# A change to a kernel

A Trainium2 kernel in Tile. Each change is traced through the code before it is run; then its result is given, and at the end why.

## The inputs

The reference program's inputs, by name, type and shape:

~~~text
L0_attn_x_seq: float32 [4, 1024, 128]
L0_attn_Wq: float32 [128, 128]
L0_attn_bq: float32 [128]
L0_attn_Wk: float32 [128, 128]
L0_attn_bk: float32 [128]
L0_attn_Wv: float32 [128, 128]
L0_attn_bv: float32 [128]
L0_attn_gamma: float32 []
L0_ffn_w_router: float32 [8, 128]
L0_ffn_w1: float32 [8, 128, 176]
L0_ffn_w2: float32 [8, 176, 128]
L0_ffn_w3: float32 [8, 128, 176]
L0_c: float32 [4, 128]
L0_wmod: float32 [128, 768]
L1_attn_Wq: float32 [4, 128, 128]
L1_attn_bq: float32 [4, 128]
L1_attn_Wk: float32 [4, 128, 128]
L1_attn_bk: float32 [4, 128]
L1_attn_Wv: float32 [4, 128, 128]
L1_attn_bv: float32 [4, 128]
L1_attn_Wo: float32 [4, 128, 128]
L1_attn_bo: float32 [4, 128]
L1_attn_W1: float32 [4, 128, 512]
L1_attn_b1: float32 [4, 512]
L1_attn_W2: float32 [4, 512, 128]
L1_attn_b2: float32 [4, 128]
L1_attn_g1: float32 [4, 128]
L1_attn_be1: float32 [4, 128]
L1_attn_g2: float32 [4, 128]
L1_attn_be2: float32 [4, 128]
L1_attn_gf: float32 [128]
L1_attn_bef: float32 [128]
L1_ffn_Wr: float32 [128, 8]
L1_ffn_br: float32 [8]
L1_ffn_W1: float32 [8, 128, 256]
L1_ffn_b1: float32 [8, 256]
L1_ffn_W2: float32 [8, 256, 128]
L1_ffn_b2: float32 [8, 128]
L1_c: float32 [4, 128]
L1_wmod: float32 [128, 768]
L2_attn_W_write: float32 [128, 128]
L2_attn_W_read: float32 [128, 128]
L2_attn_W_beta: float32 [1, 128]
L2_attn_decay: float32 [1]
L2_ffn_Wr: float32 [128, 8]
L2_ffn_br: float32 [8]
L2_ffn_W1: float32 [8, 128, 512]
L2_ffn_b1: float32 [8, 512]
L2_ffn_W2: float32 [8, 512, 128]
L2_ffn_b2: float32 [8, 128]
L2_c: float32 [4, 128]
L2_wmod: float32 [128, 768]
L3_attn_Wq: float32 [128, 128]
L3_attn_bq: float32 [128]
L3_attn_Wk: float32 [128, 128]
L3_attn_bk: float32 [128]
L3_attn_Wv: float32 [128, 128]
L3_attn_bv: float32 [128]
L3_attn_Wa: float32 [1, 128]
L3_attn_ba: float32 [1]
L3_attn_Wb: float32 [1, 128]
L3_attn_bb: float32 [1]
L3_attn_Wg: float32 [128, 128]
L3_attn_bg: float32 [128]
L3_attn_Wo: float32 [128, 128]
L3_attn_bo: float32 [128]
L3_ffn_Wp1: float32 [128, 128]
L3_ffn_bp1: float32 [128]
L3_ffn_Wp2: float32 [128, 8]
L3_ffn_bp2: float32 [8]
L3_ffn_W1: float32 [8, 128, 256]
L3_ffn_b1: float32 [8, 256]
L3_ffn_W2: float32 [8, 256, 128]
L3_ffn_b2: float32 [8, 128]
L3_ffn_Wo: float32 [128, 128]
L3_ffn_bo: float32 [128]
L3_c: float32 [4, 128]
L3_wmod: float32 [128, 768]
~~~

## The kernel

This version passes the check below. Parts that the changes do not touch are left out, as marked.

~~~python
from contextlib import ExitStack
import numpy as np
import concourse.bass as bass
import concourse.tile as tile
from concourse import mybir
from concourse._compat import with_exitstack
F32 = mybir.dt.float32
I32 = mybir.dt.int32
AF = mybir.ActivationFunctionType
ALU = mybir.AluOpType
AX = mybir.AxisListType
P = 128
B = 4
T = 1024
NS = T // P
NT = B * T
NC = NT // 512
NTL = NT // P
E = 8
L0H = 176
L0J = E * L0H // P
L1L = 4
BIG = 3.0e38
def _layout(spec):
    at, n = {}, 0
    for name, width in spec:
        at[name] = (n, n + width)
        n += width
    return at, n
_CONST, _CONST_N = _layout(
    [("ident", P), ("mu", P), ("sl", P), ("lvl", 7 * P), ("e_ji", P), ("e_ij", P), ("row1", P),
     ("n128", 1), ("p1", 1), ("pidx", 1), ("iota8", E), ("rank8", E),
     ("hm", 4), ("hsel", 16), ("bm", P), ("vm", 4 * P)]
)
_COLS_SPEC = [(f"c{i}", B) for i in range(4)] + [("l0_bq", 1), ("l0_bk", 1)]
# ... lines 36 to 40 left out
_COLS, _COLS_N = _layout(_COLS_SPEC)
_ROWS, _ROWS_N = _layout(
# ... lines 43 to 59 left out
def _constants():
    i = np.arange(P)
    out = np.zeros((P, _CONST_N), np.float32)
    def put(name, a):
        lo, hi = _CONST[name]
        out[:, lo:hi] = np.asarray(a, np.float32).reshape(P, hi - lo)
    row, col = i[:, None], i[None, :]
    put("ident", row == col)
    put("mu", row <= col)
    put("sl", col < row)
    lvl = []
# ... lines 71 to 88 left out
    def __init__(self, kind, tile_):
        self.kind, self.t, self.free_at = kind, tile_, 0.0
class Flow:
    LATENCY = 0.12
    TABLE = 1.3
    SLACK = 0.1
    def __init__(self):
        self.clock = dict.fromkeys(("PE", "DVE", "ACT", "POOL", "SP"), 0.0)
        self.free, self.marks, self.table = {}, {}, None
    def stock(self, kind, tiles):
        self.free[kind] = [Buf(kind, t) for t in tiles]
    def give(self, *bufs):
        for b in bufs:
            b.free_at = self.at
            self.free[b.kind].append(b)
    def mark(self, key, later=0.0):
        self.marks[key] = self.at + later
    def _start(self, chain):
        want = chain["want"]
        if want is None:
            return chain["t"]
        what, arg = want
# ... lines 111 to 123 left out
    def run(self, chains):
        live = [{"gen": g, "t": 0.0, "want": None, "rank": 0.0, "no": i} for i, g in enumerate(chains)]
        while live:
            ready, asked = [], set()
            for c in sorted(live, key=lambda c: (c["rank"], c["no"])):
                if c["want"] is not None and c["want"][0] == "take":
                    kind = c["want"][1][0]
                    if kind in asked:
                        continue
                    asked.add(kind)
                s = self._start(c)
                if s is not None:
                    ready.append((s, c))
            assert ready, [c["want"] for c in live]
            first = min(s for s, _ in ready)
            at, c = next((s, c) for s, c in ready if s <= first + self.SLACK)
            got = None
            if c["want"] is None or c["want"][0] == "rank":
                self.at = c["t"]
            elif c["want"][0] == "spawn":
                self.at = c["t"]
                live.append({"gen": c["want"][1], "t": c["t"], "want": None, "rank": c["rank"], "no": c["no"]})
            elif c["want"][0] == "run":
                end = c["t"]
                table, costs = c["want"][1]
                if table and table != self.table:
                    self.table = table
                    self.clock["ACT"] += self.TABLE
                for e, cost in costs.items():
                    self.clock[e] = max(self.clock[e], c["t"]) + cost
                    end = max(end, self.clock[e])
                c["t"] = self.at = end + self.LATENCY
            elif c["want"][0] == "wait":
                c["t"] = self.at = at
            else:
                kind, n = c["want"][1]
                self.free[kind].sort(key=lambda b: b.free_at)
                got = [self.free[kind].pop(0) for _ in range(n)]
                c["t"] = self.at = at
            try:
                c["want"] = c["gen"].send(got)
                if c["want"][0] == "rank":
                    c["rank"] = c["want"][1]
            except StopIteration:
                live.remove(c)
def run(table=None, **engines):
    return ("run", (table, engines))
def take(kind, n=1):
    return ("take", (kind, n))
def one(kind):
    (b,) = yield take(kind)
    return b
def rank(r):
    return ("rank", r)
def spawn(chain):
    return ("spawn", chain)
def wait(key):
    return ("wait", key)
def mm_len(n, m=P):
    return max(n, m) * 0.00167 + 0.01
def dve_len(n):
    return 0.16 + 0.00104 * n
def act_len(n):
    return 0.25 + 0.00083 * n
def pool_len(n):
    return 0.2 + 0.0021 * n
TR_LEN = 0.11
@with_exitstack
def adaln_stack_kernel(ctx: ExitStack, tc: tile.TileContext, a):
    nc = tc.nc
    V, S, G, PE = nc.vector, nc.scalar, nc.gpsimd, nc.tensor
    cp = ctx.enter_context(tc.tile_pool(name="const", bufs=1))
    dram = ctx.enter_context(tc.tile_pool(name="dram", bufs=1, space=bass.MemoryType.DRAM))
    lnp = ctx.enter_context(tc.tile_pool(name="norm", bufs=2))
    sm = ctx.enter_context(tc.tile_pool(name="small", bufs=2))
    psp = ctx.enter_context(tc.tile_pool(name="psum", bufs=6, space=bass.MemoryType.PSUM))
    acp = ctx.enter_context(tc.tile_pool(name="pacc", bufs=2, space=bass.MemoryType.PSUM))
    uid = [0]
    wk = None
    def new(pool, shape, tag, dt=F32, **kw):
        uid[0] += 1
        return pool.tile(shape, dt, tag=tag, name=f"{tag}_{uid[0]}", **kw)
    def work(tag, shape=(P, 512), **kw):
        return new(wk, list(shape), tag, **kw)
    def norm_tile(tag):
        return new(lnp, [P, 512], tag)
    def once(tag, shape, **kw):
        return new(wk, list(shape), tag, bufs=1, **kw)
    def small(tag, shape):
        return new(sm, list(shape), tag)
    def ps(shape=(P, 512)):
        t = new(psp, [P, 512], "ps")
        n = int(np.prod(shape[1:]))
        v = t[: shape[0], :n]
        if len(shape) == 3:
            v = v.rearrange("p (a b) -> p a b", a=shape[1])
        return v
    def acc():
        return new(acp, [P, 512], "acc")
    def mm(out, lhsT, rhs, start=True, stop=True):
        PE.matmul(out, lhsT, rhs, start=start, stop=stop)
    def rep(ap, n):
        return ap.unsqueeze(1).to_broadcast([ap.shape[0], n, ap.shape[1]])
    def spread(ap, n):
        return ap.unsqueeze(2).to_broadcast([ap.shape[0], ap.shape[1], n])
    def v4(t):
        return t.rearrange("p (a b) -> p a b", b=P)
    x = cp.tile([P, NT], F32, name="x")
    h = cp.tile([P, NT], F32, name="h")
    cst = cp.tile([P, _CONST_N], F32, name="cst")
    cols = cp.tile([P, _COLS_N], F32, name="cols")
    rows = cp.tile([P, _ROWS_N], F32, name="rows")
# ... lines 236 to 238 left out
    def K(name):
        lo, hi = _CONST[name]
        return cst[:, lo:hi]
    def C(name, k=0):
        lo, _ = _COLS[name]
        return cols[:, lo + k : lo + k + 1]
    def R(name):
        lo, hi = _ROWS[name]
        return rows[:, lo:hi]
    ident, mu, sl = K("ident"), K("mu"), K("sl")
    ones = cp.tile([P, P], F32, name="ones")
    V.memset(ones, 1.0)
    mean_w = cp.tile([P, P], F32, name="mean_w")
    V.memset(mean_w, 1.0 / P)
    eps5 = cp.tile([P, 1], F32, name="eps5")
    V.memset(eps5, 1e-5)
    mhalf = cp.tile([P, 4], F32, name="mhalf")
    G.memset(mhalf, -0.5)
    def steps(t):
        return t.rearrange("p (b n i) -> p b n i", b=B, n=NS)
    x4, h4 = steps(x), steps(h)
    def chunk(t, c):
        return t[:, c * 512 : (c + 1) * 512]
# ... lines 262 to 264 left out
    def load_weights(i, pool):
        n = (_W0["w2"][1], _W1_N, _W2_N, _W3_N)[i]
        t = new(pool, [P, n], f"w{i}", bufs=1)
        for lo in range(0, n, 2048):
            hi = min(lo + 2048, n)
            nc.sync.dma_start(t[:, lo:hi], a[f"w{i}"][:, lo:hi])
        wts[i] = t
    def W(i, name, k=None, width=P):
        lo, hi = (_W0, _W1, _W2, _W3)[i][name]
        return wts[i][:, lo:hi] if k is None else wts[i][:, lo + k * width : lo + (k + 1) * width]
    late = ExitStack()
    late.__enter__()
    wp1 = late.enter_context(tc.tile_pool(name="weights1", bufs=1))
    early = ExitStack()
    early.__enter__()
    wp0 = early.enter_context(tc.tile_pool(name="weights0", bufs=1))
    load_weights(0, wp0)
    mods = []
    with tc.tile_pool(name="modp", bufs=2) as mp:
        for i in range(4):
# ... lines 285 to 292 left out
            md = cp.tile([P, 6, B], F32, name=f"mod{i}")
# ... lines 294 to 309 left out
    def bcast(col4, tiles=4):
        out = ps((P, tiles, P))
        for t in range(tiles):
            mm(out[:, t, :], col4[:, t : t + 1].to_broadcast([P, P]), ident)
        return out
    def colsum(sq, weight):
        out = ps((P, 4))
        for t in range(4):
            mm(out[:, t : t + 1], sq[:, t, :], weight[:, 0:1])
        return out
# ... lines 320 to 328 left out
        S.activation(sd, var, AF.Sqrt, bias=eps5)
# ... lines 330 to 341 left out
    def mod_col(i, k, b):
        return mods[i][:, k, b : b + 1]
    def ln_step(i, n):
        layernorm(x4[:, :, n, :], h4[:, :, n, :], [(mod_col(i, 1, b), mod_col(i, 0, b)) for b in range(B)])
    def ln_chunk(i, c):
        b = c // 2
        layernorm(v4(chunk(x, c)), v4(chunk(h, c)), [(mod_col(i, 4, b), mod_col(i, 3, b))])
    def add_gated_step(i, n, val):
        for b in range(B):
            V.scalar_tensor_tensor(x4[:, b, n, :], val[:, b, :], mod_col(i, 2, b), x4[:, b, n, :], ALU.mult, ALU.add)
    def add_gated_chunk(i, c, val):
        V.scalar_tensor_tensor(chunk(x, c), val, mod_col(i, 5, c // 2), chunk(x, c), ALU.mult, ALU.add)
# ... lines 354 to 366 left out
    def flow():
        return Flow()
    def banks():
        return [ps() for _ in range(6)] + [acc() for _ in range(2)]
    def stock(fl, kind, n, shape=(P, B, P), dt=F32):
        fl.stock(kind, [new(wk, list(shape), f"{kind}{i}", bufs=1, dt=dt) for i in range(n)])
    def norm_stock(fl, n):
        fl.stock("xt", [v4(norm_tile(("ln_xc", "ln_sq", "ln_xn")[i % 3])) for i in range(n)])
        for kind, shape in (("st", (P, 4, 6)), ("mv", (P, 4, 2)), ("ve", (P, 4)), ("rs", (P, 4))):
            stock(fl, kind, 2, shape)
    def flat(t):
        return t.rearrange("p a b -> p (a b)")
    def norm(fl, src, dst, affine):
# ... lines 380 to 382 left out
        yield run(PE=4 * TR_LEN)
# ... lines 384 to 386 left out
        yield run(ACT=act_len(512))
        S.copy(xt, p)
        fl.give(pb)
        st, mv = (yield from one("st")), (yield from one("mv"))
        ve, rs = (yield from one("ve")), (yield from one("rs"))
        yield run(DVE=4 * dve_len(P) + 5 * 0.16)
# ... lines 393 to 397 left out
        yield run(POOL=1.0)
        G.tensor_tensor(rs.t, ve.t, mhalf, ALU.pow)
        yield run(DVE=4 * dve_len(P))
# ... lines 401 to 407 left out
        yield run(PE=4 * TR_LEN)
# ... lines 409 to 419 left out
    def first_max(v, m, oh, r):
        n = v.shape[1]
        V.tensor_reduce(m, v, AX.X, ALU.max)
        V.tensor_tensor(oh, v, spread(m, E), ALU.is_equal)
        V.tensor_tensor(oh, oh, rep(K("rank8"), n), ALU.mult)
        V.tensor_reduce(r, oh, AX.X, ALU.max)
        V.tensor_tensor(oh, oh, spread(r, E), ALU.is_equal)
    def route_stock(fl):
        stock(fl, "rt", 2, (P, 4, B * E))
        stock(fl, "rm", 2, (P, 3, B))
        stock(fl, "gt", 2, (E, 512))
        fl.stock("gd", [dram.tile([E, 512], F32, name=f"gd{uid[0]}_{i}") for i in range(3)])
        uid[0] += 1
    def normalise(p, s):
        V.tensor_reduce(s, p, AX.X, ALU.add)
        V.reciprocal(s, s)
        V.tensor_tensor(p, p, spread(s, E), ALU.mult)
    def route(fl, n, wr, bias):
# ... lines 438 to 442 left out
        yield run(PE=4 * mm_len(E))
        for b in range(B):
            mm(lg[:, b, :], h4[:, b, n, :], wr)
        yield run(DVE=0.5)
        if bias is not None:
            V.tensor_tensor(p, lg, rep(bias, B), ALU.add)
            lg = p
        V.tensor_reduce(m, lg, AX.X, ALU.max)
        V.tensor_tensor(p if bias is None else rest, lg, spread(m, E), ALU.subtract)
        fl.give(pb)
        if bias is None:
            yield run("exp", ACT=0.3)
            S.activation(p, p, AF.Exp)
# ... lines 456 to 477 left out
        yield run(PE=4 * TR_LEN)
# ... lines 479 to 481 left out
        yield run(ACT=act_len(512))
        S.copy(gt.t, pb.t[:E, :])
        fl.give(pb)
        yield run(SP=0.2)
# ... lines 486 to 488 left out
    def l0():
# ... lines 490 to 509 left out
        V.tensor_copy(dw, pw[:, P - 1 : P])
        V.tensor_tensor(pw[:, :P], pw[:, :P], mu, ALU.mult)
        dec, grow, g128 = pw[:, :P], pw[:, P : 2 * P], pw[:, 2 * P :]
        fl = flow()
        psum = banks()
        fl.stock("ps", psum[:7])
        fl.stock("po", psum[7:])
        norm_stock(fl, 3)
        route_stock(fl)
        fl.stock("o", [v4(norm_tile(tag)) for tag in ("ln_xc", "ln_sq", "ln_xn")])
        for kind, n in (("q", 2), ("k", 1), ("kd", 2), ("at", 2), ("qs", 2)):
            stock(fl, kind, n)
        stock(fl, "va", 2, (P, B, P + 1))
# ... lines 523 to 529 left out
        def affine(k):
            return [(mod_col(0, k + 1, b), mod_col(0, k, b)) for b in range(B)]
        def prep(w):
            for n in range(w, NS, 2):
                yield rank(n - 2)
                yield from norm(fl, x4[:, :, n, :], h4[:, :, n, :], affine(0))
                yield from prep_step(n)
        def prep_step(n):
            hn = h4[:, :, n, :]
            qb, kb = (yield from one("q")), (yield from one("k"))
            for o, nm in ((qb, "q"), (kb, "k")):
                pb = yield from one("ps")
                yield run(PE=mm_len(512))
                mm(v4(pb.t), W(0, "w" + nm), hn)
                yield run(ACT=act_len(512))
                S.activation(o.t, v4(pb.t), AF.Relu, bias=C("l0_b" + nm))
                fl.give(pb)
            va, kd = (yield from one("va")), (yield from one("kd"))
            pv, pk = yield take("ps", 2)
            yield run(PE=4 * mm_len(P) + 4 * TR_LEN)
            for b in range(B):
                mm(v4(pv.t)[:, b, :], h4[:, b, n, :], W(0, "wkv", 1))
            for b in range(B):
                PE.transpose(v4(pk.t)[:, b, :], kb.t[:, b, :], ident)
            yield run(DVE=dve_len(512), ACT=act_len(512))
            V.tensor_tensor(va.t[:, :, :P], v4(pv.t), rep(R("l0_bv"), B), ALU.add)
            S.activation(kd.t, v4(pk.t), AF.Copy, scale=dw)
            fl.give(pv, pk)
            at = yield from one("at")
            pb = yield from one("ps")
            yield run(PE=4 * mm_len(P))
            for b in range(B):
                mm(v4(pb.t)[:, b, :], kb.t[:, b, :], qb.t[:, b, :])
            yield run(DVE=dve_len(512))
            V.tensor_tensor(at.t, v4(pb.t), rep(dec, B), ALU.mult)
            fl.give(pb, kb)
            qs = None
            if n:
                qs = yield from one("qs")
                yield run(POOL=pool_len(512))
                G.tensor_tensor(qs.t, qb.t, rep(grow, B), ALU.mult)
            fl.give(qb)
            ready[n] = va, kd, at, qs
            fl.mark(("prep", n))
        def halves_of(pbs):
            return [pb.t[:, : 2 * (P + 1)].rearrange("p (a b) -> p a b", a=2) for pb in pbs]
        def state():
            for n in range(NS - 1):
                yield rank(n - 2)
                yield wait(("prep", n))
                va, kd, _, _ = ready[n]
                s = yield from one("s")
                pbs = yield take("ps", 2)
                yield run(PE=4 * mm_len(P + 1))
                for b in range(B):
                    mm(halves_of(pbs)[b // 2][:, b % 2, :], kd.t[:, b, :], va.t[:, b, :])
                yield run(DVE=2 * dve_len(2 * P + 2))
                for i, p in enumerate(halves_of(pbs)):
                    b2 = slice(2 * i, 2 * i + 2)
                    if n:
                        V.scalar_tensor_tensor(s.t[:, b2, :], states[n - 1].t[:, b2, :], g128, p, ALU.mult, ALU.add)
                    else:
                        V.tensor_copy(s.t[:, b2, :], p)
                fl.give(*pbs)
                states[n] = s
                fl.mark(("s", n))
        def attn():
            for n in range(NS):
                yield rank(n - 1)
                yield wait(("prep", n))
                va, kd, at, qs = ready.pop(n)
                if n:
                    yield wait(("s", n - 1))
                s = states[n - 1]
                o = yield from one("o")
                pbs = yield take("ps", 2)
                yield run(PE=(8 if n else 4) * mm_len(P + 1))
                for b in range(B):
                    p = halves_of(pbs)[b // 2][:, b % 2, :]
                    mm(p, at.t[:, b, :], va.t[:, b, :], True, n == 0)
                    if n:
                        mm(p, qs.t[:, b, :], s.t[:, b, :], False, True)
                rds = yield take("rd", 2)
                yield run(DVE=0.7)
                for rd, p in zip(rds, halves_of(pbs)):
                    V.tensor_scalar(rd.t, p[:, :, P], 1e-6, None, ALU.add)
                    V.reciprocal(rd.t, rd.t)
                yield run(ACT=4 * act_len(P))
                for b in range(B):
                    p = halves_of(pbs)[b // 2][:, b % 2, :P]
                    S.activation(o.t[:, b, :], p, AF.Copy, scale=rds[b // 2].t[:, b % 2 : b % 2 + 1])
                fl.give(*pbs, *rds, at)
                if n:
                    fl.give(qs)
                if n < NS - 1:
                    yield wait(("s", n))
                fl.give(va, kd)
                if n:
                    fl.give(s)
                pb = yield from one("ps")
                yield run(PE=4 * TR_LEN)
                for b in range(B):
                    PE.transpose(v4(pb.t)[:, b, :], o.t[:, b, :], ident)
                fl.give(o)
                yield run(DVE=4 * dve_len(P))
                add_gated_step(0, n, v4(pb.t))
                fl.give(pb)
                fl.mark(("x", n))
        def router():
            for n in range(NS):
                yield rank(n)
                yield wait(("x", n))
                yield from norm(fl, x4[:, :, n, :], h4[:, :, n, :], affine(3))
                gt, gd = yield from route(fl, n, W(0, "wr"), None)
                fl.give(gt)
                routed[n] = gd
                fl.mark(("routed", n))
        def gate_loads():
            for n in range(NS):
                yield rank(n)
                yield wait(("gates", n))
                yield wait(("routed", n))
                gd = routed.pop(n)
                for j in range(L0J):
                    g = yield from one("gate")
                    lo = j * P
                    cuts = [lo] + [e * L0H for e in range(E + 1) if lo < e * L0H < lo + P] + [lo + P]
                    yield run(SP=0.2 * len(cuts))
                    for c0, c1 in zip(cuts, cuts[1:]):
                        e = c0 // L0H
                        nc.sync.dma_start(g.t[c0 - lo : c1 - lo, :], gd.t[e, :].partition_broadcast(c1 - c0))
                    gates[n, j] = g
                    fl.mark(("gate", n, j), 3.0)
                fl.give(gd)
        def experts(w, ways):
            for i in range(w, NS * L0J, ways):
                n, j = divmod(i, L0J)
                yield rank(n + 4 + j / L0J)
                yield wait(("gate", n, j))
                hn = h4[:, :, n, :]
                u = yield from one("fu")
                pa, pb = yield take("ps", 2)
                yield run(PE=2 * mm_len(512))
                mm(v4(pa.t), W(0, "w1", j), hn)
                mm(v4(pb.t), W(0, "w3", j), hn)
                yield run("silu", ACT=act_len(512))
                S.activation(u.t, pa.t, AF.Silu)
                yield run(DVE=dve_len(512))
                V.tensor_tensor(u.t, u.t, pb.t, ALU.mult)
                fl.give(pa, pb)
                g = gates.pop((n, j))
                yield run(POOL=pool_len(512))
                G.tensor_tensor(u.t, u.t, g.t, ALU.mult)
                fl.give(g)
                if n not in pos:
                    pos[n] = None
                    pos[n] = [(yield from one("po")), 0]
                    fl.mark(("po", n))
                yield wait(("po", n))
                yield run(PE=mm_len(512))
                po, k = pos[n]
                mm(po.t, W(0, "w2", j), u.t, k == 0, k == L0J - 1)
                pos[n][1] += 1
                fl.give(u)
                if k == L0J - 1:
                    yield run(DVE=4 * dve_len(P))
                    for b in range(B):
                        V.scalar_tensor_tensor(
                            x4[:, b, n, :], v4(po.t)[:, b, :], mod_col(0, 5, b), x4[:, b, n, :], ALU.mult, ALU.add
                        )
                    fl.give(po)
        fl.run([state(), attn(), prep(0), prep(1), router(), gate_loads()] + [experts(w, 4) for w in range(4)])
    def l1_attn():
        y4 = h4
        fl = flow()
        for kind, n in (("q", 3), ("k", 3), ("kt", 2), ("v", 2), ("rb", 2), ("fe", 2), ("tmp", 2), ("rde", 1),
                        ("at", 8), ("y1", 2), ("fu", 3)):
            stock(fl, kind, n)
        psum = banks()
        fl.stock("ps", psum[:3])
        fl.stock("acc", psum[3:4])
        fl.stock("sp", psum[4:])
        norm_stock(fl, 3)
        fl.stock("z", [v4(norm_tile(tag)) for tag in ("ln_xc", "ln_sq", "ln_xn")])
        stock(fl, "qx", 2, (P, 4, B, P))
        stock(fl, "vz", 2, (P, B, 544))
        stock(fl, "rd", 2, (P, B, 16))
        for b in fl.free["vz"]:
            G.memset(b.t, 0.0)
        kv, ks = once("kv", (P, B, P)), once("ks", (P, B))
        ahead, behind = -3, 1
        def first():
            for n in range(NS):
                yield rank(n + ahead)
                yield from norm(fl, x4[:, :, n, :], y4[:, :, n, :], [(mod_col(1, 1, b), mod_col(1, 0, b)) for b in range(B)])
                fl.mark(("y", 0, n))
        def prep(which):
            for l in range(L1L):
                for n in range(which, NS, 2):
                    yield rank(l * NS + n + ahead)
                    yield wait(("y", l, n))
                    yield from prep_step(l, n)
        def prep_step(l, n):
            yn = y4[:, :, n, :]
            qb, kb = (yield from one("q")), (yield from one("k"))
            es = yield take("fe", 2)
            for e, o, nm in zip(es, (qb, kb), "qk"):
                pb = yield from one("ps")
                yield run(PE=mm_len(512))
                mm(v4(pb.t), W(1, "w" + nm, l), yn)
                yield run(DVE=dve_len(512), ACT=act_len(512))
                V.tensor_scalar(flat(e.t), pb.t, C(f"l1_b{nm}{l}"), 0.0, ALU.add, ALU.min)
                S.activation(flat(o.t), pb.t, AF.Relu, bias=C(f"l1_b{nm}{l}"))
                fl.give(pb)
            vb = yield from one("v")
            vp = yield from one("ps")
            yield run(PE=4 * mm_len(P))
            for b in range(B):
                mm(v4(vp.t)[:, b, :], y4[:, b, n, :], W(1, "wv", l))
            yield run("exp", ACT=2 * act_len(512))
            for e in es:
                S.activation(e.t, e.t, AF.Exp)
            yield run(POOL=2 * pool_len(512))
            for e, o in zip(es, (qb, kb)):
                G.tensor_tensor(o.t, o.t, e.t, ALU.add)
            fl.give(*es)
            q, k = qb.t, kb.t
            lo = _ROWS["l1_bv"][0] + l * P
            yield run(DVE=dve_len(512))
            V.tensor_tensor(vb.t, v4(vp.t), rep(rows[:, lo : lo + P], B), ALU.add)
            fl.give(vp)
            kt = yield from one("kt")
            kp = yield from one("ps")
            yield run(PE=4 * TR_LEN)
            for b in range(B):
                PE.transpose(v4(kp.t)[:, b, :], k[:, b, :], ident)
            yield run(ACT=act_len(512))
            S.copy(kt.t, v4(kp.t))
            fl.give(kp)
            if n or l:
                yield wait(("ks", l, n - 1) if n else ("ks", l - 1, NS - 1))
            qc = yield from one("tmp")
            cb = yield from one("ps")
            cum = v4(cb.t)
            yield run(PE=4 * mm_len(P))
            for b in range(B):
                mm(cum[:, b, :], kt.t[:, b, :], mu)
            if n:
                yield run(DVE=4 * dve_len(P) + 0.15)
                for b in range(B):
                    V.scalar_tensor_tensor(
                        qc.t[:, b, :], cum[:, b, :], ks[:, b : b + 1], q[:, b, :], ALU.add, ALU.mult
                    )
                V.tensor_tensor(ks, ks, cum[:, :, P - 1], ALU.add)
            else:
                yield run(DVE=dve_len(512) + 0.15)
                V.tensor_tensor(qc.t, cum, q, ALU.mult)
                V.tensor_copy(ks, cum[:, :, P - 1])
            fl.mark(("ks", l, n))
            fl.give(cb)
            rd = yield from one("rd")
            db = yield from one("ps")
            den = db.t[:, : B * 16].rearrange("p (a b) -> p a b", a=B)
            yield run(PE=4 * mm_len(16))
            for b in range(B):
                mm(den[:, b, :], qc.t[:, b, :], K("hsel"))
            fl.give(qc)
            yield run(DVE=0.8)
            V.tensor_scalar(rd.t, den, 1e-6, None, ALU.add)
            V.reciprocal(rd.t, rd.t)
            fl.give(db)
            rde = yield from one("rde")
            yield run(POOL=0.6)
            G.tensor_copy(rde.t.rearrange("p b (h e) -> p (b h) e", e=8), spread(rd.t.rearrange("p b h -> p (b h)"), 8))
            fl.give(rd)
            rb = yield from one("rb")
            rp = yield from one("ps")
            yield run(PE=4 * TR_LEN)
            for b in range(B):
                PE.transpose(v4(rp.t)[:, b, :], rde.t[:, b, :], ident)
            fl.give(rde)
            yield run(ACT=act_len(512))
            S.copy(rb.t, v4(rp.t))
            fl.give(rp)
            qx, vz = (yield from one("qx")), (yield from one("vz"))
            yield run(ACT=4 * act_len(512), POOL=4 * 0.45)
            for s in range(4):
                S.activation(qx.t[:, s, :, :], q, AF.Copy, scale=K("hm")[:, s : s + 1])
            for b in range(B):
                to = vz.t[:, b, :].rearrange("p (j r) -> p j r", r=136)[:, :, :P]
                G.tensor_copy(
                    to.rearrange("p j (g s) -> p j g s", s=32)[:, :, :, :8],
                    vb.t[:, b, :].rearrange("p (g j e) -> p j g e", g=4, j=4),
                )
            ready[l, n] = (qb, kb, kt, vb, rb, qx, vz)
            fl.mark(("prep", l, n))
        ready = {}
        ats, nums = {}, {}
        every = [(l, n) for l in range(L1L) for n in range(NS)]
        def scores():
            for l, n in every:
                yield rank(l * NS + n)
                yield wait(("prep", l, n))
                k, qx = ready[l, n][1].t, ready[l, n][5].t
                for b in range(B):
                    sps = yield take("sp", 4)
                    yield run(PE=mm_len(512) + 0.2)
                    for d in (2, 3, 1, 0):
                        g = slice(32 * d, 32 * d + 32)
                        mm(v4(sps[d].t), k[g, b, :], qx[g, :, b, :])
                    ats[l, n, b] = [sps, None, None]
                    fl.mark(("scores", l, n, b))
        def mask_dve():
            for l, n in every:
                yield rank(l * NS + n)
                for b in range(B):
                    yield wait(("scores", l, n, b))
                    sps = ats[l, n, b][0]
                    at3 = yield take("at", 3)
                    yield run(DVE=3 * dve_len(512))
                    for d in range(3):
                        V.tensor_tensor(at3[d].t, v4(sps[d].t), rep(mu, 4), ALU.mult)
                    fl.give(*sps[:3])
                    ats[l, n, b][1] = at3
                    fl.mark(("dve", l, n, b))
        def mask_act():
            for l, n in every:
                yield rank(l * NS + n)
                for b in range(B):
                    yield wait(("scores", l, n, b))
                    sp = ats[l, n, b][0][3]
                    a = yield from one("at")
                    yield run(ACT=act_len(512))
                    S.copy(a.t, v4(sp.t))
                    fl.give(sp)
                    yield run(POOL=pool_len(512))
                    G.tensor_tensor(a.t, a.t, rep(mu, 4), ALU.mult)
                    ats[l, n, b][2] = a
                    fl.mark(("act", l, n, b))
        def state():
            for l, n in every:
                yield rank(l * NS + n)
                yield wait(("prep", l, n))
                _, _, kt, vb, _, _, _ = ready[l, n]
                if n < NS - 1:
                    if n:
                        t = yield from one("tmp")
                    kp = yield from one("ps")
                    yield run(PE=4 * mm_len(P))
                    for b in range(B):
                        mm(v4(kp.t)[:, b, :], kt.t[:, b, :], vb.t[:, b, :])
                    if n:
                        yield run(DVE=dve_len(512))
                        V.tensor_tensor(t.t, v4(kp.t), rep(K("bm"), B), ALU.mult)
                        fl.give(kp)
                        yield wait(("inter", l, n))
                        yield run(POOL=pool_len(512))
                        G.tensor_tensor(kv, kv, t.t, ALU.add)
                        fl.give(t)
                    else:
                        if l:
                            yield wait(("inter", l - 1, NS - 1))
                        yield run(DVE=dve_len(512))
                        V.tensor_tensor(kv, v4(kp.t), rep(K("bm"), B), ALU.mult)
                        fl.give(kp)
                fl.give(kt, vb)
                fl.mark(("kv", l, n))
        def values():
            for l, n in every:
                yield rank(l * NS + n)
                nb = yield from one("acc")
                num = v4(nb.t)
                yield wait(("prep", l, n))
                if n:
                    yield wait(("kv", l, n - 1))
                    q = ready[l, n][0].t
                    yield run(PE=4 * mm_len(P))
                    for b in range(B):
                        PE.matmul(
                            num[:, b, :], kv[:, b, :], q[:, b, :], start=b == 0, stop=False, skip_group_check=True
                        )
                    fl.mark(("inter", l, n))
                for b in range(B):
                    yield wait(("dve", l, n, b))
                    yield wait(("act", l, n, b))
                    _, at3, a = ats.pop((l, n, b))
                    at4 = at3 + [a]
                    vz = ready[l, n][6].t
                    yield run(PE=4 * mm_len(P) + 0.3)
                    for s in range(4):
                        for d in (3, 2, 1, 0):
                            g = slice(32 * d, 32 * d + 32)
                            PE.matmul(
                                num[g, b, :], vz[:, b, s * P + 32 * d : s * P + 32 * d + 32], at4[d].t[:, s, :],
                                start=n == 0 and s == 0 and b == 0, stop=s == 3, skip_group_check=True,
                            )
                    fl.give(*at4)
                nums[l, n] = nb
                fl.mark(("num", l, n))
        def attn_out():
            for l, n in every:
                yield rank(l * NS + n)
                yield wait(("num", l, n))
                nb = nums.pop((l, n))
                qb, kb, kt, vb, rb, qx, vz = ready.pop((l, n))
                at = yield from one("tmp")
                yield run(DVE=dve_len(512))
                V.tensor_tensor(at.t, v4(nb.t), rb.t, ALU.mult)
                fl.give(nb, qb, kb, rb, qx, vz)
                z = yield from one("z")
                pb = yield from one("ps")
                yield run(PE=mm_len(512))
                mm(v4(pb.t), W(1, "wo", l), at.t)
                fl.give(at)
                yield run(DVE=dve_len(512))
                V.scalar_tensor_tensor(z.t, v4(pb.t), C(f"l1_bo{l}"), y4[:, :, n, :], ALU.add, ALU.add)
                fl.give(pb)
                ready["z", l, n] = z
                fl.mark(("z", l, n))
        def tail(which):
            for l in range(L1L):
                for n in range(which, NS, 2):
                    yield rank(l * NS + n + behind)
                    yield wait(("z", l, n))
                    yield from tail_step(l, n, ready.pop(("z", l, n)))
        def tail_step(l, n, z):
            y1 = yield from one("y1")
            yield from norm(fl, z.t, y1.t, [(C(f"l1_g1{l}"), C(f"l1_be1{l}"))])
            fl.give(z)
            po = yield from one("ps")
            for f in range(4):
                u = yield from one("fu")
                pb = yield from one("ps")
                yield run(PE=mm_len(512))
                mm(pb.t, W(1, "w1", 4 * l + f), flat(y1.t))
                yield run("gelu", ACT=act_len(512))
                S.activation(flat(u.t), pb.t, AF.Gelu, bias=C(f"l1_b1{l}", f))
                fl.give(pb)
                yield run(PE=mm_len(512))
                mm(po.t, W(1, "w2", 4 * l + f), flat(u.t), f == 0, f == 3)
                fl.give(u)
            yield run(DVE=dve_len(512))
            V.scalar_tensor_tensor(flat(y1.t), po.t, C(f"l1_b2{l}"), flat(y1.t), ALU.add, ALU.add)
            fl.give(po)
            yn = y4[:, :, n, :]
            yield from norm(fl, y1.t, yn, [(C(f"l1_g2{l}"), C(f"l1_be2{l}"))])
            fl.give(y1)
            fl.mark(("y", l + 1, n))
            if l == L1L - 1:
                o = yield from one("y1")
                yield from norm(fl, yn, o.t, [(C("l1_gf"), C("l1_bef"))])
                yield run(DVE=4 * dve_len(P))
                add_gated_step(1, n, o.t)
                fl.give(o)
        chains = [attn_out(), state(), values(), mask_dve(), mask_act(), scores()]
        fl.run(chains + [tail(0), tail(1), prep(0), prep(1), first()])
    def l1_ffn():
        fl = flow()
        psum = banks()
        fl.stock("ps", psum[:6])
        fl.stock("po", psum[6:])
        norm_stock(fl, 3)
        route_stock(fl)
        stock(fl, "ex", 2, (P, B, E))
        stock(fl, "fu", 6, (P, 512))
        stock(fl, "gate", 12, (P, 512))
        routed, gates, pos = {}, {}, {}
        def router():
            for n in range(NS):
                yield rank(n - 1)
                affine = [(mod_col(1, 4, b), mod_col(1, 3, b)) for b in range(B)]
                yield from norm(fl, x4[:, :, n, :], h4[:, :, n, :], affine)
                gt, gd = yield from route(fl, n, W(1, "wr"), R("l1f_br"))
                po = yield from one("po")
                yield run(PE=mm_len(512))
                mm(po.t, W(1, "fb2")[:E, :], gt.t, True, False)
                pos[n] = [po, 0]
                fl.give(gt)
                routed[n] = gd
                fl.mark(("routed", n))
        def gate_loads():
            for n in range(NS):
                yield rank(n)
                yield wait(("gates", n))
                yield wait(("routed", n))
                gd = routed.pop(n)
                for e in range(E):
                    g = yield from one("gate")
                    yield run(SP=0.2)
                    nc.sync.dma_start(g.t, gd.t[e, :].partition_broadcast(P))
                    gates[n, e] = g
                    fl.mark(("gate", n, e), 3.0)
                fl.give(gd)
        def experts(w, ways):
            for i in range(w, NS * E, ways):
                n, e = divmod(i, E)
                yield rank(n + e / E)
                yield wait(("gate", n, e))
                hn = h4[:, :, n, :]
                g = gates.pop((n, e))
                us = yield take("fu", 2)
                for j, u in enumerate(us):
                    pa = yield from one("ps")
                    yield run(PE=mm_len(512))
                    mm(v4(pa.t), W(1, "fw1", 2 * e + j), hn)
                    yield run(ACT=act_len(512))
                    S.activation(u.t, pa.t, AF.Relu, bias=C("l1f_b1", 2 * e + j))
                    fl.give(pa)
                yield run(DVE=dve_len(512), POOL=pool_len(512))
                V.tensor_tensor(us[0].t, us[0].t, g.t, ALU.mult)
                G.tensor_tensor(us[1].t, us[1].t, g.t, ALU.mult)
                fl.give(g)
                yield run(PE=2 * mm_len(512))
                po, k = pos[n]
                for j, u in enumerate(us):
# ... lines 1045 to 1055 left out
    def tri_inverse(fl, key, cl, w):
        lvl, lv = K("lvl"), {}
        def masks():
            for k in range(7):
                b = yield from one(f"lv{w}")
                yield run(POOL=pool_len(512))
                G.tensor_tensor(b.t, cl.t, rep(lvl[:, k * P : (k + 1) * P], B), ALU.mult)
                lv[k] = b
                fl.mark((key, k))
            fl.give(cl)
# ... lines 1066 to 1069 left out
        yield run(PE=4 * TR_LEN)
        for b in range(B):
            PE.transpose(v4(pb.t)[:, b, :], lv[0].t[:, b, :], ident)
        yield run(DVE=dve_len(512))
        V.tensor_tensor(ub.t, rep(ident, B), v4(pb.t), ALU.subtract)
        fl.give(lv[0], pb)
        for k in range(1, 7):
            yield wait((key, k))
            tb, db = (yield from one("iT")), (yield from one("iD"))
            pd, pt = yield take("ps", 2)
            yield run(PE=4 * mm_len(P) + 4 * TR_LEN)
            for b in range(B):
# ... lines 1082 to 1084 left out
            yield run(ACT=2 * act_len(512))
            S.copy(db.t, v4(pd.t))
            S.copy(tb.t, v4(pt.t))
            fl.give(pd, pt, lv[k])
            nb = yield from one("iU")
# ... lines 1090 to 1098 left out
    def log_sigmoid(out, v, tag):
        n = v.shape[1]
        t = small(tag + "t", (P, n))
        V.tensor_scalar(t, v, -1.0, None, ALU.mult)
        V.tensor_tensor(t, t, v, ALU.min)
        S.activation(t, t, AF.Exp)
        S.activation(t, t, AF.Ln, bias=ones[:, 0:1])
        V.scalar_tensor_tensor(out, v, 0.0, t, ALU.min, ALU.subtract)
    def delta_stock(fl, ways):
        fl.stock("ps", banks())
        norm_stock(fl, 3)
        for kind, n in (("iU", 2 * ways + 1), ("iT", ways), ("iD", ways), ("cl", ways)):
            stock(fl, kind, n)
        for w in range(ways):
            stock(fl, f"lv{w}", 2)
        stock(fl, "rn", ways, (P, 4))
        stock(fl, "ns", 2, (P, 4))
    def unit_keys(fl, src, kt, kf):
        pb = yield from one("ps")
        yield run(PE=4 * TR_LEN)
        for b in range(B):
            PE.transpose(v4(pb.t)[:, b, :], src[:, b, :], ident)
        yield run(ACT=act_len(512))
        S.copy(kt, v4(pb.t))
        fl.give(pb)
        st, mv = (yield from one("st")), (yield from one("mv"))
        ns, rn = (yield from one("ns")), (yield from one("rn"))
        yield run(DVE=4 * dve_len(P) + 7 * 0.16)
# ... lines 1127 to 1133 left out
        yield run(POOL=1.0)
        G.tensor_tensor(rn.t, ns.t, mhalf, ALU.pow)
        yield run(DVE=4 * dve_len(P))
# ... lines 1137 to 1140 left out
        yield run(PE=4 * TR_LEN)
        for b in range(B):
            PE.transpose(v4(pb.t)[:, b, :], kt[:, b, :], ident)
        yield run(ACT=act_len(512))
        S.copy(kf, v4(pb.t))
        fl.give(pb)
    def add_gated(fl, i, n, val):
        yield run(DVE=4 * dve_len(P))
        add_gated_step(i, n, val)
    def norms(fl, i, early, w):
        for n in range(w, NS, 2):
            yield rank(n - early)
            affine = [(mod_col(i, 1, b), mod_col(i, 0, b)) for b in range(B)]
            yield from norm(fl, x4[:, :, n, :], h4[:, :, n, :], affine)
            fl.mark(("h", n))
    def l2_attn():
# ... lines 1157 to 1161 left out
        S.activation(up, K("e_ji"), AF.Exp, scale=lg)
        V.tensor_tensor(up, up, mu, ALU.mult)
        de_row = once("l2_der", (P, P))
        S.activation(de_row, K("row1"), AF.Exp, scale=lg)
# ... lines 1166 to 1171 left out
        fl = flow()
# ... lines 1173 to 1179 left out
        def prep(w):
            for n in range(w, NS, ways):
                yield rank(n - 2)
                yield wait(("h", n))
                yield from prep_step(n, w)
        def prep_step(n, w):
# ... lines 1186 to 1209 left out
            for b in range(B):
                V.scalar_tensor_tensor(cl.t[:, b, :], gm[:, b, :], be.t[:, b : b + 1], lo, ALU.mult, ALU.mult)
            V.tensor_tensor(am.t, gm, rep(up, B), ALU.mult)
            fl.give(pb)
            kbd, kdw, kde = (yield from one("kbd")), (yield from one("kdw")), (yield from one("kde"))
            def side():
# ... lines 1216 to 1224 left out
                if n:
                    G.tensor_tensor(kde.t, kf.t, rep(de_row, B), ALU.mult)
                fl.give(kt, kf)
                fl.mark(("side", n))
# ... lines 1229 to 1285 left out
        def out():
            for n in range(NS):
                yield rank(n - 1)
                yield wait(("vn", n))
                _, _, am, _, _, kde = ready.pop(n)
                vn, s = news.pop(n), states[n - 1]
                o, o2 = (yield from one("o")), (yield from one("o2"))
                pb = yield from one("ps")
# ... lines 1294 to 1298 left out
                yield run(ACT=act_len(512))
                S.copy(o.t, v4(pb.t))
                fl.give(pb, vn, am, kde)
                pb = yield from one("ps")
# ... lines 1303 to 1313 left out
    def pick(lg, tag):
        oh = once(tag + "oh", (P, B, E))
        first_max(lg, small(tag + "m", (P, B)), oh, small(tag + "r", (P, B)))
        V.tensor_tensor(oh, oh, rep(K("iota8"), B), ALU.mult)
        i = small(tag + "i", (P, B))
        V.tensor_reduce(i, oh, AX.X, ALU.add)
        return i
    def l2_ffn():
# ... lines 1322 to 1329 left out
        lg = small("pk", (P, B, E))
        V.tensor_tensor(lg, p, rep(R("l2f_br"), B), ALU.add)
        ws = gather(pick(lg, "pk"), a["g2"], G2_N, "g2")
        for c in range(NC):
# ... lines 1334 to 1344 left out
    def l3_attn():
        z4 = steps(once("z", (P, NT)))
        ways = 3
        fl = flow()
# ... lines 1349 to 1358 left out
        def gates():
            for n in range(NS):
                yield rank(n - 9)
                yield wait(("h", n))
                pb = yield from one("ps")
                yield run(PE=mm_len(512))
                mm(v4(pb.t), W(3, "wg"), h4[:, :, n, :])
                yield run("sigmoid", ACT=act_len(512))
                S.activation(z4[:, :, n, :], v4(pb.t), AF.Sigmoid, bias=C("l3_bg"))
                fl.give(pb)
                fl.mark(("z", n))
        def prep(w):
            for n in range(w, NS, ways):
                yield rank(n - 2)
                yield wait(("h", n))
                yield from prep_step(n, w)
        def prep_step(n, w):
# ... lines 1376 to 1388 left out
            for half in range(2):
# ... lines 1390 to 1395 left out
                b2 = slice(2 * half, 2 * half + 2)
                V.tensor_tensor(vb.t[:, b2, :], p[:, :, :P], rep(R("l3_bv"), 2), ALU.add)
                V.tensor_tensor(abt[:, b2, :], p[:, :, P:], rep(R("l3_bab"), 2), ALU.add)
                fl.give(pb)
            yield wait(("z", NS - 1))
# ... lines 1401 to 1413 left out
            yield run(PE=mm_len(4))
            mm(pb.t[:, :B], mu, la.t)
            yield run(DVE=0.18)
            V.tensor_copy(cum.t, pb.t[:, :B])
# ... lines 1418 to 1438 left out
            yield run(ACT=act_len(512))
            S.copy(lo.t, v4(pb.t))
            fl.give(pb)
            cl = yield from one("cl")
# ... lines 1443 to 1453 left out
            def side():
# ... lines 1455 to 1458 left out
                if n < NS - 1:
                    for b in range(B):
                        G.tensor_scalar(kdw.t[:, b, :], kt.t[:, b, :], up.t[:, b, P - 1 : P], None, ALU.mult)
                G.tensor_tensor(up.t, up.t, rep(mu, B), ALU.mult)
                if n:
                    for b in range(B):
# ... lines 1465 to 1489 left out
        def state():
            for n in range(NS):
# ... lines 1492 to 1534 left out
                if n < NS - 1:
# ... lines 1536 to 1540 left out
                    yield run(ACT=act_len(512))
                    S.copy(s.t, v4(pb.t))
                    fl.give(pb)
                    states[n] = s
                fl.mark(("s", n))
        def out():
            for n in range(NS):
                yield rank(n - 1)
                yield wait(("un", n))
                un, ut = news.pop(n)
                pb = yield from one("ps")
                yield run(PE=4 * TR_LEN)
                for b in range(B):
                    PE.transpose(v4(pb.t)[:, b, :], un.t[:, b, :], ident)
                yield run(ACT=act_len(512))
                S.copy(ut.t, v4(pb.t))
                fl.give(pb)
                yield wait(("r", n))
                fl.give(un)
                _, _, _, _, kt, up, crow, qb = ready.pop(n)
                o, o2 = (yield from one("o")), (yield from one("o2"))
                pb = yield from one("ps")
# ... lines 1563 to 1593 left out
    def l3_ffn():
# ... lines 1595 to 1599 left out
        S.activation(hid, p, AF.Gelu, bias=C("l3_fbp1"))
# ... lines 1601 to 1603 left out
        lg = small("pk", (P, B, E))
        V.tensor_tensor(lg, p, rep(R("l3f_bp2"), B), ALU.add)
        m = small("pkm", (P, B))
        V.tensor_reduce(m, lg, AX.X, ALU.max)
# ... lines 1608 to 1635 left out
    for i, half in enumerate([l0, l1_attn, l1_ffn, l2_attn, l2_ffn, l3_attn, l3_ffn]):
        if half is l1_attn:
            early.close()
        if half is l2_attn:
            late.close()
        with tc.tile_pool(name=f"half{i}", bufs=2) as wk:
            half()
def _packed(inputs):
    d = {k: np.asarray(v) for k, v in inputs.items()}
    f = np.float32
    def pack(at, n, parts):
        out = np.zeros((P, n), f)
        for name, v in parts.items():
            lo, hi = at[name]
            v = np.asarray(v)
            v = v.reshape(v.shape[0], -1)
            out[: v.shape[0], lo:hi] = v
        return out
    def by_rows(w):
        return w.reshape(-1, P, w.shape[-1]).transpose(1, 0, 2)
# ... lines 1656 to 1674 left out
    }
    out["rows"] = np.concatenate([rows[k].reshape(-1) for k in _ROWS]).astype(f, copy=False)
    for i in range(4):
        out[f"wmod{i}"] = np.ascontiguousarray(d[f"L{i}_wmod"])
# ... lines 1679 to 1701 left out
    def table(pre):
        w1, w2 = d[pre + "W1"], d[pre + "W2"]
        nf = w1.shape[2] // P
        return np.concatenate([
            w1, w2.reshape(E, nf, P, P).transpose(0, 2, 1, 3).reshape(E, P, nf * P),
            d[pre + "b1"].reshape(E, nf, P).transpose(0, 2, 1), d[pre + "b2"].reshape(E, P, 1),
        ], 2).reshape(E * P, -1)
# ... lines 1709 to 1711 left out
def kernel(**inputs):
# ... lines 1713 to 1718 left out
    aps = {
        k: nc.dram_tensor(f"in_{k}", v.shape, _mybir.dt.from_np(v.dtype), kind="ExternalInput").ap()
        for k, v in arrays.items()
    }
    aps["out"] = nc.dram_tensor("out_x", (P, NT), F32, kind="ExternalOutput").ap()
# ... lines 1724 to 1728 left out
~~~

## The check

Each version is built for the chip and then run in the instruction-level simulator with its race detector on. The run must end, and the outputs must be finite and agree with the reference within bounds. A version can fail by a data race, a semaphore race, a deadlock, NaN or inf, wrong values, a read of memory that it has not written, or a refusal by the build. The simulator fills memory that was never written with NaN and refuses most reads of bytes that still belong to an earlier tile. Tile gives a tile its slot at its first write; tiles of one tag take their slots in the order in which the code first writes them, while other ready work may be reordered; a deadlock over slots is found when the kernel is built. The race detector takes semaphore waits and drains, with what follows from them, as order. Queue order serves between TensorE's matmuls and transposes, except in the row-tile case below; on another engine it does not order a compute instruction's write after an earlier compute instruction's read, whatever the distance. It also counts as data races, when nothing orders them, two engines on one PSUM bank and 32-partition quadrant, reads included; two matmuls from different row tiles of one tiling mode into one bank and quadrant; and two Pool instructions in which different Q7 cores both read or both write the same 16 partitions, the cores being counted from each operand's start partition. A wait on an engine's compute instruction covers its earlier compute instructions. Most reads of SBUF or PSUM bytes last written under another tensor's name are refused, padding included.

## Change 1, to the kernel above

~~~diff
--- before.py
+++ after.py
@@ -708,7 +708,7 @@
         psum = banks()
         fl.stock("ps", psum[:3])
         fl.stock("acc", psum[3:4])
-        fl.stock("sp", psum[4:])
+        fl.stock("sp", [psum[4:]])
         norm_stock(fl, 3)
         fl.stock("z", [v4(norm_tile(tag)) for tag in ("ln_xc", "ln_sq", "ln_xn")])
         stock(fl, "qx", 2, (P, 4, B, P))
@@ -832,24 +832,31 @@
                 yield wait(("prep", l, n))
                 k, qx = ready[l, n][1].t, ready[l, n][5].t
                 for b in range(B):
-                    sps = yield take("sp", 4)
-                    yield run(PE=mm_len(512) + 0.2)
+                    quad = yield from one("sp")
+                    yield run(PE=mm_len(512) + 0.3)
+                    mm(v4(quad.t[3])[:, 0, 0:1], k[:32, b, :], qx[:32, 0, b, 0:1])
                     for d in (2, 3, 1, 0):
                         g = slice(32 * d, 32 * d + 32)
-                        mm(v4(sps[d].t), k[g, b, :], qx[g, :, b, :])
-                    ats[l, n, b] = [sps, None, None]
+                        mm(v4(quad.t[d]), k[g, b, :], qx[g, :, b, :])
+                    ats[l, n, b] = [quad, None, None]
                     fl.mark(("scores", l, n, b))
+        def through(quad):
+            if half_read.pop(quad, None) is None:
+                half_read[quad] = fl.at
+                return
+            fl.give(quad)
+        half_read = {}
         def mask_dve():
             for l, n in every:
                 yield rank(l * NS + n)
                 for b in range(B):
                     yield wait(("scores", l, n, b))
-                    sps = ats[l, n, b][0]
+                    quad = ats[l, n, b][0]
                     at3 = yield take("at", 3)
                     yield run(DVE=3 * dve_len(512))
                     for d in range(3):
-                        V.tensor_tensor(at3[d].t, v4(sps[d].t), rep(mu, 4), ALU.mult)
-                    fl.give(*sps[:3])
+                        V.tensor_tensor(at3[d].t, v4(quad.t[d]), rep(mu, 4), ALU.mult)
+                    through(quad)
                     ats[l, n, b][1] = at3
                     fl.mark(("dve", l, n, b))
         def mask_act():
@@ -857,11 +864,11 @@
                 yield rank(l * NS + n)
                 for b in range(B):
                     yield wait(("scores", l, n, b))
-                    sp = ats[l, n, b][0][3]
+                    quad = ats[l, n, b][0]
                     a = yield from one("at")
                     yield run(ACT=act_len(512))
-                    S.copy(a.t, v4(sp.t))
-                    fl.give(sp)
+                    S.copy(a.t, v4(quad.t[3]))
+                    through(quad)
                     yield run(POOL=pool_len(512))
                     G.tensor_tensor(a.t, a.t, rep(mu, 4), ALU.mult)
                     ats[l, n, b][2] = a
~~~

### Trace

1. Hunks, in order.
- H1: `fl.stock("sp", [psum[4:]])` makes one `Buf` whose `.t` is a list of four PSUM tiles: `psum[4]`, `psum[5]` (tag "ps") and `psum[6]`, `psum[7]` (tag "acc").
- H2, `scores`: takes that one `Buf`, raises the PE cost by 0.1, and adds a matmul into `quad.t[3]`, column 0, with operands on partitions 0–31. The four `d` matmuls now index `quad.t[d]`.
- H2, `through` and `half_read`: the `Buf` goes back on the second of two calls.
- H2, `mask_dve`: reads `quad.t[0..2]` and calls `through`.
- H3, `mask_act`: reads `quad.t[3]` and calls `through`.
- No pool, tag or space changes. Tile writes all semaphores.

2. H1 and tile identity. `banks()` returns six `ps()` and two `acc()`, so `psum[4:]` has four entries, each [128, 512] fp32, one bank each. Before the change, `take("sp", 4)` returned them sorted by `free_at`, so the map from `d` to bank could vary per trip. Now it is fixed: d=0→`psum[4]`, 1→`psum[5]`, 2→`psum[6]`, 3→`psum[7]`. `Buf.__init__` only stores `tile_`, so a list is accepted. `_start` is partly left out. Slot counts stay at 6 for "ps" and 2 for "acc". `psum[7]` is now first written before `psum[6]`; both have a slot, since `acp` has `bufs=2` and this half creates two such tiles.

3. `through`. Trip (0,0,0): the first caller finds `pop` returning None, stores `fl.at` and returns. `fl.at` is a float, so it is never None. The second caller pops it and runs `fl.give(quad)`. The dict is then empty for trip (0,0,1), and likewise through (3,7,3): 128 trips, 256 calls, 128 gives. Can `scores` retake the `Buf` with a reader not yet traced? Both calls stand after their reads in the code, and the give needs both. Can the flow stall? `mask_dve` takes 3 "at" and `mask_act` takes 1, from a stock of 8, and `values` returns 4 per trip. The old `scores` also needed all four banks back, which meant both readers. The condition is the same. `half_read` is bound before `fl.run`, and `Buf` as printed defines no equality, so it hashes by identity.

4. Operands of the added matmul. `lhsT = k[:32, b, :]` is [32, 128], `rhs = qx[:32, 0, b, 0:1]` is [32, 1], and the output `v4(quad.t[3])[:, 0, 0:1]` is [128, 1] fp32 in PSUM. K=32, M=128, N=1. Both inputs are SBUF at partition 0. `k` is written in `prep_step` by `S.activation(flat(o.t), ...)` and `G.tensor_tensor(o.t, o.t, e.t, ALU.add)`. `qx` is written by `S.activation(qx.t[:, s, :, :], q, AF.Copy, ...)` for s=0..3. Both precede `fl.mark(("prep", l, n))`. `colsum` shows the one-column form `mm(out[:, t : t + 1], ...)`, and one fp32 column is a 4-byte aligned write inside one bank. Nothing printed makes it illegal, and no unwritten byte is read.

5. Values. The added matmul has `start=True, stop=True`, a closed group. The d=3 matmul also has `start=True` and writes all 512 columns on 128 partitions of the same bank. The Trainium skill, "PSUM — Partial Sum Buffer", states that a first matmul clears the bank's written-bits and overwrites. If d=3 lands after the added one, column 0 holds the right score and `S.copy` reads correct data. The numbers therefore depend only on that order.

6. PE neighbours, trip (0,0,0). Traced sequence, as row tile → bank:
- added: rows 0–31 → `psum[7]`
- d=2: rows 64–95 → `psum[6]`
- d=3: rows 96–127 → `psum[7]`
- d=1: rows 32–63 → `psum[5]`
- d=0: rows 0–31 → `psum[4]`

The Trainium skill, "TensorE: Matmul & The Clock Gate", states that the row tile position follows the operands' start partition and that K=32 matmuls in different row groups run concurrently. The added matmul sits in row tile 0 and d=3 in row tile 96. Both are K=32, M=128, so they share one tiling mode. Both write `psum[7]` on all four quadrants, and column 0 overlaps. In the passing code each bank received exactly one row-tiled write per trip, with an engine read and a semaphore between trips. This pair is new.

7. What orders the pair? Tile records a write-after-write dependency between two TensorE instructions and leaves it to queue order, without a semaphore. The check accepts queue order between TensorE instructions except between matmuls from different row tiles of one tiling mode into one bank and quadrant. That same skill page says matmuls start and end in program order, but it also shows them overlapping in flight, and the PSUM page cited in step 5 says different row tiles may not access one bank at once and software must synchronise them. Order must come from a semaphore wait or a drain.

8. Could a wait on d=2 or d=3 carry that order? Such a wait would have to be on something that itself follows the added matmul's completion.
- d=2 waits for the previous trip's DVE read of `psum[6]`. That read is traced before the added matmul and depends only on earlier PE work.
- d=3 needs the previous ACT read of `psum[7]`. The added matmul already waits for that, being the first writer, so d=3 needs nothing newer.
- The operand waits of d=3 are on `prep_step` writes, which do not depend on the added matmul.
- No ACT or DVE instruction reads `psum[7]` between the two writes; `S.copy` comes after d=3.

Tile may place other ready PE work between them. A wait there would help only if its producer had waited on a PE tick at or after the added matmul. That needs a full PE→engine→PE round trip inside a gap where d=2 and d=3 are already next in priority. It cannot be counted on for 128 trips. A middle trip such as (1,4,2) and the last, (3,7,3), have the same sequence.

9. Remaining places. `mask_dve` reads banks 4, 5, 6 and `mask_act` reads bank 7, so the two readers never share a bank. The next trip's writes follow those reads through Tile's cross-engine waits. Across trips each bank keeps its row tile, apart from `psum[7]`: d=3 of one trip and the added matmul of the next are separated by the ACT read, which waits on the first and is waited on by the second. The changed costs move only the trace order of the chains, and each `take`/`give` pair still brackets its use.

10. Forecast. Space, operands, flow and values in program order hold. The fault is the pair of writes to `psum[7]` from row tiles 0 and 96 with only queue order between them. It is met at trip (0,0,0) of `l1_attn` and recurs on every trip. The detector should report it as a data race. A refusal at build for the same pair is possible but rests on nothing printed, so it ranks lower.

Verdict before the run: it fails with a data race (chance of passing: 10 in 100).

### Result

The version failed with a data race.

~~~text
PsumBankConflict: PSUM bank conflict (core 0): PE WRITE(acc_150_2185) and the earlier PE WRITE(acc_150_2185) both use PSUM bank 6, partitions 0-31, and nothing orders them: the earlier instruction is PE instruction #790 and engine PE is only synchronized with PE instructions through #787. PSUM collision: two Tensor Engine matmuls from different row tiles (stationary operands at SBUF partitions 0 and 96, tiling mode 32x128) write the same PSUM bank quadrant (partitions 0-127 and 0-127) without ordering. The PE array runs different row tiles of one tiling mode concurrently; on trn2 this is NRT error 1004 (PSUM_COLLISION) at 4 or more fp32 columns per matmul and silently wrong sums at 1-2 columns.
Prior Instruction I-2444 :  PE Matmult out=[dt.float32@acc_150_2185_set:[[512, 128], [1, 1]]] in=[dt.float32@qx0_165_2200_set+128:[[2048, 32], [1, 1]], dt.float32@k0_116_2151_set+128:[[512, 32], [1, 128]]] start_tensor_calc=True stop_tensor_calc=True tile_size=(32, 128) tile_position=(0, 0) 
Current Instruction I-2446 :  PE Matmult out=[dt.float32@acc_150_2185_set:[[512, 128], [1, 512]]] in=[dt.float32@qx0_165_2200_set+196736:[[2048, 32], [512, 4], [1, 128]], dt.float32@k0_116_2151_set+49280:[[512, 32], [1, 128]]] start_tensor_calc=True stop_tensor_calc=True tile_size=(32, 128) tile_position=(96, 0)  update:S[PE_49]++1
~~~

## Trying a fix

Steps 6 and 7 found it. The prior matmul, tile position (0, 0), is the added one; the current one, (96, 0), is d=3. Offset 128 in `k` makes the reported trip b=1. A repair must put both writes in one row tile: the added operands move to partition 96.

~~~diff
--- before.py
+++ after.py
@@ -835,5 +835,5 @@
                     quad = yield from one("sp")
                     yield run(PE=mm_len(512) + 0.3)
-                    mm(v4(quad.t[3])[:, 0, 0:1], k[:32, b, :], qx[:32, 0, b, 0:1])
+                    mm(v4(quad.t[3])[:, 0, 0:1], k[96:, b, :], qx[96:, 0, b, 0:1])
                     for d in (2, 3, 1, 0):
                         g = slice(32 * d, 32 * d + 32)
~~~

The added matmul and d=3 now share row tile 96, where queue order serves their two writes of `psum[7]`. Across trips the ACT read still separates them. The operands are written before the prep mark, d=3 overwrites column 0, and no space or count changes. d=2, between the two, writes another bank. The remaining risk is a second fault later in the run, hidden by the first, such as in the handing back of the four banks; it looks small. Chance of passing: 92 in 100.

The patched version passed the check.

The pass confirms that one row tile for both writes of `quad.t[3]` suffices; the patched version was not run on a chip. The patch cures the fault: the conflicting pair is gone, and no wait was added. "A repair must put both writes in one row tile" was too strict: a semaphore wait or a drain between the two writes would also order them. It gives up only the added matmul's place in row tile 0. Keeping those operands and writing `quad.t[0]`, the bank of d=0, would also put both writes in one row tile; no run tested that.

## Why change 1 failed

Matmuls from different row tiles of one tiling mode may not write one bank and quadrant at once, and software must order them: the message says so, in agreement with the Trainium skill, "PSUM — Partial Sum Buffer". Before the change, the `d = 3` matmul was its bank's single PE write per trip, with an engine read and its waits between trips.

A chip is exposed too: that page reports error 1004 from 4 columns per matmul and wrong sums at 1-2. No run here shows what a chip does with 1 column against 512.

The trace in hindsight. Steps 6 to 8 decided it: row tiles 0 and 96 into `quad.t[3]`, no wait between.

Step 9, "`mask_act` reads bank 7": the message puts that tile in bank 6; list indices were used as bank numbers.

Step 10, "met at trip (0,0,0)" and "recurs on every trip": the reported pair has b = 1, and `k0` and `qx0` do not fix `l` and `n`. `for b in range(B)` puts the b = 0 trip of the same `l` and `n` before it, on the same tile, and no conflict was reported there; nothing printed shows why.

Step 3 rested on left-out lines, likely those of `_start` and the head of `Buf`; the patched version keeps `through` unchanged and passed. The doubt about a build refusal is settled: the failing version was built and run. No second fault showed.

To carry over. When a matmul whose operands cover only part of the 128 partitions is added or moved, list for each PSUM bank the operand start partitions of all matmuls that write it between two engine reads. Writes from two different row tiles of one tiling mode to one bank and quadrant need a semaphore wait or drain between them, even if one writes a single column.
